# Transformer layer with per-sequence LoRA attention and low-rank expert feed-forward stage

A Trainium2 kernel in raw Bass, and a series of changes to it. Each change is traced through the code, then its result is given.

Four stages, `folding1`, `attend`, `folding2` and `forward`, run one after another on every engine inside one block, and explicit semaphore counts order the work. A float32 operand is split into an `F32R` high part, copied by the scalar engine, and a low part, subtracted by the vector or gpsimd engine; the tensor engine adds three products of the parts. In attention the loop takes 16 units of 128 tokens: step u projects unit u, computes the scores and softmax of unit u - 1, and multiplies the probabilities of unit u - 2 with the values. Scores and value products use `s_ps` in PSUM banks 4 and 5, while transposes pass through `t_ps` in banks 6 and 7. A few weights of the second fold are loaded early, in step 1; during the last steps the rest are loaded, and all are split between the attention instructions.

## The inputs

The reference program's inputs, by name, type and shape:

~~~text
x: float32 [32, 64, 1024]
itok_B_0_2: int32 [32]
itok_B_0_7: int32 [32]
L0_cond_W: float32 [1024, 1024]
L0_cond_lora_A: float32 [5, 1024, 32]
L0_cond_lora_B_w: float32 [1024, 32]
L0_attn_w_qkv: float32 [1536, 1024]
L0_attn_b_qkv: float32 [1536]
L0_attn_w_o: float32 [1024, 1024]
L0_attn_b_o: float32 [1024]
L0_cond2_W: float32 [1024, 1024]
L0_cond2_Wr: float32 [8, 1024]
L0_cond2_A: float32 [8, 16, 1024]
L0_cond2_B: float32 [8, 1024, 16]
L0_ffn_W_base: float32 [1024, 1024]
L0_ffn_b_base: float32 [1024]
L0_ffn_W_router: float32 [8, 1024]
L0_ffn_A: float32 [8, 16, 1024]
L0_ffn_B: float32 [8, 1024, 16]
~~~

## The kernel

This version passes the check below. Parts that the changes do not touch are left out, as marked.

~~~python
import numpy as np
import concourse.bass as bass
from concourse import mybir
from collections import namedtuple
from contextlib import ExitStack
F32 = mybir.dt.float32
F32R = mybir.dt.float32r
BF16 = mybir.dt.bfloat16
I32 = mybir.dt.int32
ALU = mybir.AluOpType
ACT = mybir.ActivationFunctionType
AX = mybir.AxisListType
P = 128
BATCH, SEQ, D = 32, 64, 1024
TOK = BATCH * SEQ
UNITS = TOK // P
BPU = P // SEQ
KT = D // P
HEADS, KVH, HD = 32, 8, 32
GRP = HEADS // KVH
QUADS = KVH // 4
QKV = (HEADS + 2 * KVH) * HD
QK = (HEADS + KVH) * HD
BANK = 512
NCH = QKV // BANK
LAB, LR = 5, 32
EXP, ER = 8, 16
ERS = EXP * ER
GATED = EXP + ERS
FOUT = D + GATED
FCOLS = FOUT + GATED
FCH = 256
SCALE = float(HD) ** -0.5
LORA_SCALE = 0.5
MOE_SCALE = 2.0
LANG_BIAS = 5.0
HALF = KT // 2
def need(engine, semaphore, value):
    if isinstance(value, int) and value <= 0:
        return
    engine.wait_ge(semaphore, value)
Programs = namedtuple("Programs", "sync scalar gpsimd vector tensor")
def build(nc, a):
    with ExitStack() as ctx:
        names = {}
        def sem(name):
            if name not in names:
                names[name] = ctx.enter_context(nc.semaphore(name))
            return names[name]
        a = dict(a, attn=nc.dram_tensor("attn_scratch", (UNITS, P, KT * P), F32, kind="Internal").ap())
        psum = ctx.enter_context(nc.psum_tensor("psum", [P, 8, BANK], F32))
        with ExitStack() as shared:
            _, lb1_h = (shared.enter_context(nc.sbuf_tensor(n, shape, dt)) for n, shape, dt in (
                ("slots_0_1", [P, 2, D], F32), ("lb_h", [P, KT, P], F32R)))
        ring = ctx.enter_context(nc.sbuf_tensor("ring", [P, 4, D], F32))
        with ExitStack() as shared:
            _, x1, x1_out, a_raw, index = (shared.enter_context(nc.sbuf_tensor(n, shape, dt)) for n, shape, dt in (
                ("x_place", [P, 2, D], F32), ("x1", [P, D], F32), ("x1_out", [P, D], F32),
                ("a_raw", [P, BPU, KT, LR], F32), ("index", [1, BATCH], I32)))
        with ExitStack() as shared:
            _, wo_raw = (shared.enter_context(nc.sbuf_tensor(n, shape, F32)) for n, shape in (
                ("c_h_place", [P, 4, D]), ("wo_raw", [P, 2, D])))
        c = ctx.enter_context(nc.sbuf_tensor("c_high_low", [P, 2, 2, KT, FCH], F32R))
# ... lines 64 to 72 left out
        with nc.Block() as block:
# ... lines 74 to 81 left out
            @block.gpsimd
            def _(pool):
                for stage in (folding1, attend, folding2, forward):
                    stage.gpsimd(pool)
# ... lines 86 to 93 left out
def halves(c, b):
    flat = c[:, b, :, :].rearrange("p k c -> p (k c)")
    return flat[:, 0:D], flat[:, D:2 * D]
def by_tile(flat):
    return flat.rearrange("p (k t) -> p k t", k=KT)
class Fold:
    TILES = KT + 1
    GROUP = 3
    SETS = ((0, 1, 2), (5, 6, 7))
    FIRST = 4
# ... lines 104 to 156 left out
    def high_half(self, act, ch, e, h):
        act.wait_ge(self.chunk_loaded[h], 16 * (ch + 1))
        act.activation(self.c_h[:, self.buffer(e), self.half(h), :], self.raw_chunk(h), ACT.Copy).then_inc(self.chunk_high, 1)
    def high_chunk(self, act, ch, e):
        for h in range(2):
            self.high_half(act, ch, e, h)
    def high_w(self, act, k):
        act.wait_ge(self.w_loaded[k], 16)
        act.activation(self.w_h[:, k, :], self.w_raw[k], ACT.Copy).then_inc(self.w_high, 1)
    def high_lora(self, act):
        act.wait_ge(self.lb_loaded, 16)
        act.wait_ge(self.w_low, KT)
        for r in range(0, self.high_cols, self.lr):
            last = act.activation(self.lb_h[:, :, r:r + self.lr], self.lb_raw, ACT.Copy)
        last.then_inc(self.lb_high, 1)
    def high_out(self, act, i, j, e, width, src):
        dst = self.out_h(i, j, e, width) if i < KT else self.lora_h(j, e, width)
        act.activation(dst, src, ACT.Copy).then_inc(self.out_high, 1)
    def copy_side(self, act, ch, e, i, width):
        act.wait_ge(self.done, ch * self.TILES + i + 1)
        if i >= self.GROUP:
            act.wait_ge(self.out_low, ch * self.TILES + i + 1 - self.GROUP)
        act.activation(self.sums[:, i % self.GROUP, 0:width], self.tile_ps(e, i, 2 * width)[:, width:2 * width], ACT.Copy).then_inc(self.copied, 1)
    def high_first(self, act):
        for i in range(self.TILES):
# ... lines 182 to 185 left out
    def high_later(self, act, beside_last, before_end=None):
        def step(j, e, width, last):
            ch = 2 * j + e
            for i in range(self.TILES):
                if last and before_end and i == self.TILES - self.GROUP:
                    before_end()
                if last and self.sums is not None:
                    if i % self.GROUP == 0:
                        for n in range(i, i + self.GROUP):
                            self.copy_side(act, ch, e, n, width)
                    act.wait_ge(self.summed, i + 1)
                else:
                    act.wait_ge(self.done, ch * self.TILES + i + 1)
                self.high_out(act, i, j, e, width, self.tile(e, i, width, last))
                if i == 0:
                    if last:
                        beside_last(act)
                    else:
                        self.high_chunk(act, ch + 1, 1 - e)
        self.later_chunks(act, step)
    def low_half(self, dve, ch, e, h):
        dve.wait_ge(self.chunk_high, 2 * ch + h + 1)
        high = self.c_h[:, self.buffer(e), self.half(h), :]
        dve.tensor_tensor(self.c_l[:, self.buffer(e), self.half(h), :], self.raw_chunk(h), high.bitcast(F32), ALU.subtract).then_inc(self.chunk_low, 1)
    def low_chunk(self, dve, ch, e):
        for h in range(2):
            self.low_half(dve, ch, e, h)
    def low_lora(self, dve):
# ... lines 214 to 219 left out
        else:
            low = self.lb_l[:, :, :]
        dve.tensor_tensor(low, self.lb_raw, high, ALU.subtract).then_inc(self.lb_low, 1)
    def low_out(self, dve, i, j, e, width, src):
        pairs = [(self.out_l(i, j, e, width), self.out_h(i, j, e, width), src)] if i < KT else self.lora_l(j, e, width, src)
# ... lines 225 to 231 left out
    def low_later(self, dve, before_end=None):
        def step(j, e, width, last):
            ch = 2 * j + e
            for i in range(self.TILES):
                if last and before_end and i == self.TILES - self.GROUP:
                    before_end()
                if last and self.sums is not None and i % self.GROUP == 0:
                    for n in range(i, i + self.GROUP):
                        self.add_up(dve, e, n, width)
                dve.wait_ge(self.out_high, ch * self.TILES + i + 1)
                self.low_out(dve, i, j, e, width, self.tile(e, i, width, last))
                if i == 0 and not last:
                    self.low_chunk(dve, ch + 1, 1 - e)
        self.later_chunks(dve, step)
    def add_up(self, dve, e, i, width):
        dve.wait_ge(self.copied, i + 1)
        total = self.sums[:, i % self.GROUP, 0:width]
        dve.tensor_tensor(total, self.tile_ps(e, i, width), total, ALU.add).then_inc(self.summed, 1)
    def low_w(self, dve, k):
        dve.wait_ge(self.w_high, k + 1)
        dve.tensor_tensor(self.w_l[:, k, :], self.w_raw[k], self.w_h[:, k, :].bitcast(F32), ALU.subtract).then_inc(self.w_low, 1)
    def products(self, pe, out, i, k, e, width, start, only=None, beside=False):
        cols = slice(i * P, (i + 1) * P)
        sh, sl = (self.w_h[:, k, cols], self.w_l[:, k, cols]) if i < KT else (self.lb_h[:, k, :], self.lb_l[:, k, :])
        ch, cl = (c[:, self.buffer(e), k, 0:width] for c in (self.c_h, self.c_l))
        if beside:
            both = self.c[:, :, self.buffer(e), k, 0:width]
# ... lines 259 to 268 left out
        return mm
    def first(self, pe, k):
        if k % HALF == 0:
            pe.wait_ge(self.chunk_low, k // HALF + 1)
        for n in range(3):
            if n == 0:
                pe.wait_ge(self.w_high, k + 1)
            elif n == 2:
                pe.wait_ge(self.w_low, k + 1)
            for i in range(KT):
                self.products(pe, self.first_ps(i), i, k, 0, FCH, k == 0 and i < self.FIRST, n)
# ... lines 280 to 284 left out
        def step(j, e, width, last):
            ch = 2 * j + e
            for g in range(0, self.TILES, self.GROUP):
                for k in range(KT):
                    if g == 0 and k % HALF == 0:
                        pe.wait_ge(self.chunk_low, 2 * ch + k // HALF + 1)
                    for i in range(g, g + self.GROUP):
                        if k == 0 and not (isinstance(ch, int) and ch == 1 and g == 0):
                            pe.wait_ge(self.out_low, ch * self.TILES + i + 1 - 2 * self.GROUP)
                        beside = last and self.sums is not None
                        mm = self.products(pe, self.tile_ps(e, i, 2 * width if beside else width), i, k, e, width, k == 0, beside=beside)
                    if last and g + self.GROUP == self.TILES and k < KT - 1:
                        mm.then_inc(self.w_free, 1)
        self.later_chunks(pe, step)
def fold_qkv(nc, a, sem, keep, psum, ring, c, lb_h):
    def sb(name, shape, dt=F32R, stack=keep):
        return stack.enter_context(nc.sbuf_tensor(name, shape, dt))
    with nc.sbuf_tensor("w_raw", [P, KT, D], F32) as raw:
# ... lines 303 to 316 left out
    def up(j, e, w):
        return pb[:, bass.ds((2 * j + e) * FCH, w)]
# ... lines 319 to 326 left out
def folding_qkv(fold, sem, begin_next):
# ... lines 328 to 342 left out
        def step(j, e, width, last):
            fold.load_next_chunk(sp, 2 * j + e)
        fold.later_chunks(sp, step)
    def scalar(act):
        act.wait_ge(lead_in, 16)
        act.activation(high[:, 0:1, :], raw[:, 0:1, :], ACT.Copy).then_inc(lead_high, 1)
        act.wait_ge(w0_in, 16)
        act.activation(fold.w_h[:, 0, left], fold.w_raw[0][:, left], ACT.Copy).then_inc(w0_high, 1)
        act.wait_ge(fold.w_loaded[0], 16)
        act.activation(fold.w_h[:, 0, right], fold.w_raw[0][:, right], ACT.Copy).then_inc(fold.w_high, 1)
        act.wait_ge(fold.chunk_loaded[0], 16)
        act.activation(high[:, 1:HALF, :], raw[:, 1:HALF, :], ACT.Copy).then_inc(fold.chunk_high, 1)
        for k in range(1, KT):
            if k == 2:
# ... lines 357 to 361 left out
        fold.high_later(act, begin_next)
    def gpsimd(pool):
        pass
    def vector(dve):
        dve.wait_ge(lead_high, 1)
        dve.tensor_tensor(low[:, 0:1, :], raw[:, 0:1, :], high[:, 0:1, :].bitcast(F32), ALU.subtract).then_inc(lead_low, 1)
        fold.low_w(dve, 0)
        dve.wait_ge(fold.chunk_high, 1)
        dve.tensor_tensor(low[:, 1:HALF, :], raw[:, 1:HALF, :], high[:, 1:HALF, :].bitcast(F32), ALU.subtract).then_inc(fold.chunk_low, 1)
        for k in range(1, KT):
            if k == 2:
# ... lines 373 to 378 left out
    def lead(pe):
        pe.wait_ge(lead_high, 1)
        pe.wait_ge(w0_high, 1)
        for n in range(3):
            if n == 1:
                pe.wait_ge(lead_low, 1)
            elif n == 2:
                pe.wait_ge(fold.w_low, 1)
            for i in range(KT):
                if n == 0 and i == KT // 2:
# ... lines 389 to 402 left out
def attention(nc, a, sem, keep, psum, ring, c_h, c_l, a_raw, index, fold1, fold2):
    def sb(name, shape, dt=F32):
        return keep.enter_context(nc.sbuf_tensor(name, shape, dt))
# ... lines 406 to 413 left out
    NH = HEADS + KVH
# ... lines 415 to 422 left out
    smax, ssum, sinv = (sb(n, [P, BPU, 2, KVH]) for n in ("smax", "ssum", "sinv"))
    pt_h, pt_l = (sb(n, [P, QUADS, 2, 2, P], F32R) for n in ("pt_h", "pt_l"))
    attn = ring[:, 2, :].rearrange("p (k b t) -> p k b t", k=KT, b=BPU)
    cos, sin = sb("cos", [P, HD // 2]), sb("sin", [P, HD // 2])
    hmask = sb("hmask", [P, 4])
    ident = sb("ident", [P, P])
    mask_l = sb("mask_l", [P, P], BF16)
    mask_r = sb("mask_r", [P, BANK], BF16)
    mask_f = prob[:, 0, :, :, :].rearrange("p g c k -> p (g c k)")
    out = [psum[:, n, :].rearrange("p (o c) -> p o c", o=2) for n in range(2)] + [psum[:, 2, 0:FCH], psum[:, 3, 0:FCH]]
    down_ps = psum[:, 3, FCH:FCH + BPU * LR]
    s_ps, t_ps = psum[:, 4:6, :], psum[:, 6:8, :]
    low_ps = t_ps[:, 1, 0:P]
    const_in, index_in, mask_ready = sem("const_in"), sem("index_in"), sem("mask_ready")
    x_in = [sem("x_in0"), sem("x_in1")]
    a_in = sem("a_in")
    x_high, x_low, a_high, a_low = sem("x_high"), sem("x_low"), sem("a_high"), sem("a_low")
    half_done = sem("half_done")
    low_copied, low_t, low_high, low_ready = sem("low_copied"), sem("low_t"), sem("low_high"), sem("low_ready")
    qkv_done, qkv_out = sem("qkv_done"), sem("qkv_out")
    bank_out, low_done = sem("bank_out"), sem("low_done")
    rot_re, rot_im, rotated = sem("rot_re"), sem("rot_im"), sem("rotated")
    qk_t, qk_high, qk_low = sem("qk_t"), sem("qk_high"), sem("qk_low")
    k_out, k_high, k_low = sem("k_out"), sem("k_high"), sem("k_low")
    v_high, v_low, vb_zero, vb_high, vb_low = (sem(n) for n in ("v_high", "v_low", "vb_zero", "vb_high", "vb_low"))
    s_done, s_max, s_sub, s_exp, s_sum, s_inv, s_norm = (
        sem(n) for n in ("s_done", "s_max", "s_sub", "s_exp", "s_sum", "s_inv", "s_norm"))
    pt_done, pt_high, pt_low = sem("pt_done"), sem("pt_high"), sem("pt_low")
    pv_done, pv_out, stored = sem("pv_done"), sem("pv_out"), sem("attn_stored")
    consts = [(b_bc[:, :], a["b_qkv"].partition_broadcast(P)), (cos[:, :], a["cos"]), (sin[:, :], a["sin"]),
              (hmask[:, :], a["hmask"]), (ident[:, :], a["ident"]), (mask_f[:, BANK:BANK + P], a["mask_l"]),
              (mask_f[:, 0:BANK], a["mask_r"])]
    def k_tiles():
        return keys[:, :].rearrange("p (n t) -> p n t", t=SEQ)
    def q_ps(turn, at, n):
        return t_ps[:, turn, at * P:(at + n) * P].rearrange("p (n b t) -> p n b t", n=n, b=BPU)
    def diag(vb, b, h):
        flat = vb[h * SEQ:(h + 1) * SEQ, b, :, :, :, :].rearrange("p q j c d -> p q (j c d)")
        return flat.rearrange("p q (m d) -> p q m d", d=HD)[:, :, h:h + 7:6, :]
    TURNS = [(0, ["k0", "k1", 0, 1]), (1, [2, 3, 4, 5]), (0, [6, 7])]
    def steps(engine, step):
        step(0, True, False, False, True)
        step(1, True, True, False, True)
        with engine.Fori(2, UNITS - 1) as u:
            step(u, True, True, True, True)
        step(UNITS - 1, True, True, True, False)
        step(UNITS, False, True, True, False)
        step(UNITS + 1, False, False, True, False)
    def ks(half):
        return slice(half * HALF, (half + 1) * HALF)
    def sync(sp):
# ... lines 474 to 477 left out
        def load_a(u):
            need(sp, a_low, u)
            for b in range(BPU):
                lab = sp.value_load(index[0:1, bass.ds(u * BPU + b, 1)], min_val=0, max_val=LAB - 1)
                sp.dma_start(a_raw[:, b, :, :], a["lora_a"][bass.ds(lab, 1), :, :, :].rearrange("o p k r -> (o p) k r")).then_inc(a_in, 16)
        def step(u, main, score, value, nxt):
            w = u - 2
            if nxt:
                load_x(u + 1)
                load_a(u + 1)
            if score and not value:
                sp.wait_ge(fold2.chunk_low, 2)
                for k in range(fold2.early):
                    fold2.load_w(sp, k)
            if score and not main:
                sp.wait_ge(half_done, 2 * UNITS)
                for k in range(fold2.early, KT):
                    fold2.load_w(sp, k)
                sp.wait_ge(x_low, 2 * UNITS)
                fold2.load_lora(sp)
                sp.wait_ge(fold2.w_low, fold2.early)
                for h in range(2):
                    fold2.load_chunk(sp, 1, h)
            if value:
                sp.wait_ge(pv_out, 2 * w + 2)
                sp.dma_start(a["attn"][bass.ds(w, 1), :, :].rearrange("o p c -> (o p) c"),
                             attn[:, :, :, :].rearrange("p k b t -> p (k b t)")).then_inc(stored, 16)
# ... lines 505 to 507 left out
        sp.wait_ge(fold1.done, fold1.TILES * (fold1.chunks - 1))
        sp.dma_start(index[:, :], a["labeler"]).then_inc(index_in, 16)
        sp.wait_ge(index_in, 16)
        load_a(0)
        sp.wait_ge(fold1.done, fold1.TILES * fold1.chunks)
        for dst, src in consts:
            sp.dma_start(dst, src).then_inc(const_in, 16)
        for h in range(2):
            fold2.load_chunk(sp, 0, h)
        steps(sp, step)
        sp.wait_ge(stored, 16 * UNITS)
    def high_x(act, u, half):
        act.wait_ge(x_in[half], 16 * (u + 1))
        need(act, half_done, 2 * u + half - 1)
        act.activation(x_h[:, ks(half), :], x_raw[:, ks(half), :], ACT.Copy).then_inc(x_high, 1)
    def high_a(act, u):
        act.wait_ge(a_in, 32 * (u + 1))
        need(act, low_done, u)
        act.activation(a_h[:, :, :].rearrange("p k (b r) -> p b k r", b=BPU), a_raw[:, :, :, :], ACT.Copy).then_inc(a_high, 1)
    def begin(act):
        high_x(act, 0, 0)
        high_a(act, 0)
        high_x(act, 0, 1)
    def scalar(act):
        def queries(v, turn, at, n0, n1):
            return act.activation(q_h[:, :, n0:n1, :].rearrange("p b n t -> p n b t"), q_ps(turn, at, n1 - n0), ACT.Copy)
        def values_out(w, b):
            act.wait_ge(pv_done, 2 * w + b + 1)
            if b == 0:
                need(act, stored, 16 * w)
            act.activation(attn[:, :, b, :], s_ps[:, b, :].rearrange("p (k t) -> p k t", k=KT), ACT.Copy).then_inc(pv_out, 1)
        def probs_high(w, b):
            act.wait_ge(pt_done, 2 * w + b + 1)
            act.activation(pt_h[:, :, :, :, :].rearrange("p q j g t -> p q (j g t)"), t_ps[:, :, :], ACT.Copy).then_inc(pt_high, 1)
        def exp_scores(v, b, sums):
            act.wait_ge(s_sub, 2 * v + b + 1)
            if sums:
                for g in range(2):
                    for c in range(KVH):
                        last = act.activation(prob[:, 0, g, c, :], prob[:, 0, g, c, :], ACT.Exp, scale=SCALE, accum_out=ssum[:, 0, g, c:c + 1])
            else:
                last = act.activation(prob[:, b, :, :, :], prob[:, b, :, :, :], ACT.Exp, scale=SCALE)
            last.then_inc(s_exp, 1)
        def step(u, main, score, value, nxt):
            v, w = u - 1, u - 2
            if value:
                probs_high(w, 0)
            if score:
                act.wait_ge(qkv_out, v + 1)
                act.activation(v_hl[:, 0, :, :, :, :].rearrange("p q j h d -> p (q j h d)"), qkv[:, QK:QKV], ACT.Copy).then_inc(v_high, 1)
            if value:
                if score and not main:
# ... lines 560 to 571 left out
            if score:
                act.wait_ge(qk_t, 3 * v + 1)
                need(act, k_low, v)
                act.activation(keys[:, :], t_ps[:, 0, 0:QUADS * P], ACT.Copy).then_inc(k_out, 1)
                queries(v, 0, 2, 0, 2).then_inc(qk_high, 1)
                act.wait_ge(qk_t, 3 * v + 2)
                queries(v, 1, 0, 2, 6).then_inc(qk_high, 1)
                act.wait_ge(k_out, v + 1)
                for c in range(4):
                    act.activation(k_h[:, :, :, c, :].rearrange("p q b t -> p (q b) t"), k_tiles(), ACT.Copy, scale=hmask[:, c:c + 1]).then_inc(k_high, 1)
                act.wait_ge(qk_t, 3 * v + 3)
                queries(v, 0, 0, 6, 8).then_inc(qk_high, 1)
# ... lines 584 to 592 left out
            if nxt:
                high_x(act, u + 1, 0)
            if score:
                if not main:
                    fold2.high_w(act, 5)
                    fold2.high_w(act, 6)
                exp_scores(v, 0, main)
                if not main:
                    fold2.high_w(act, 7)
                exp_scores(v, 1, False)
            if main:
                act.wait_ge(low_done, u + 1)
                for b in range(BPU):
                    rows = slice(b * SEQ, (b + 1) * SEQ)
                    last = act.activation(low4[rows, :, :], down_ps[rows, b * LR:(b + 1) * LR].unsqueeze(1).to_broadcast([SEQ, 4, LR]), ACT.Copy, scale=LORA_SCALE)
                last.then_inc(low_copied, 1)
                act.wait_ge(low_t, u + 1)
                act.activation(lows[:, :], low_ps, ACT.Copy).then_inc(low_high, 1)
            if nxt:
                high_a(act, u + 1)
                high_x(act, u + 1, 1)
            elif main:
                act.wait_ge(half_done, 2 * UNITS)
                fold2.high_w(act, 0)
        act.wait_ge(const_in, 16 * len(consts))
        act.activation(mask_r[:, :], mask_f[:, 0:BANK], ACT.Copy)
        act.activation(mask_l[:, :], mask_f[:, BANK:BANK + P], ACT.Copy).then_inc(mask_ready, 1)
        fold2.high_chunk(act, 0, 0)
        steps(act, step)
    def gpsimd(pool):
        def split_x(u, half):
            pool.wait_ge(x_high, 2 * u + half + 1)
            pool.tensor_tensor(x_l[:, ks(half), :], x_raw[:, ks(half), :], x_h[:, ks(half), :].bitcast(F32), ALU.subtract).then_inc(x_low, 1)
        def split_a(u):
            pool.wait_ge(a_high, u + 1)
            pool.tensor_tensor(a_l[:, :, :].rearrange("p k (b r) -> p b k r", b=BPU), a_raw[:, :, :, :],
                               a_h[:, :, :].bitcast(F32).rearrange("p k (b r) -> p b k r", b=BPU), ALU.subtract).then_inc(a_low, 1)
        def normalise(v, b):
            pool.wait_ge(s_inv, 2 * v + b + 1)
            rows = prob[:, b, :, :, :].rearrange("p g c k -> p (g c) k")
            pool.tensor_tensor(rows, rows, sinv[:, b, :, :].rearrange("p g c -> p (g c)").unsqueeze(2).to_broadcast([P, 2 * KVH, SEQ]),
                               ALU.mult).then_inc(s_norm, 1)
        def step(u, main, score, value, nxt):
            v = u - 1
            if score:
                pool.wait_ge(rot_re, v + 1)
                pool.tensor_tensor(roped[:, :, :, 0], roped[:, :, :, 0], rot_t[:, 0, :, :], ALU.subtract).then_inc(rotated, 1)
                pool.wait_ge(rot_im, v + 1)
                pool.tensor_tensor(roped[:, :, :, 1], roped[:, :, :, 1], rot_t[:, 1, :, :], ALU.add).then_inc(rotated, 1)
            if nxt:
                split_x(u + 1, 0)
            if score:
                normalise(v, 0)
            if nxt:
                split_a(u + 1)
                split_x(u + 1, 1)
            if score:
                normalise(v, 1)
        split_x(0, 0)
        split_a(0)
        split_x(0, 1)
        pool.wait_ge(fold1.done, fold1.TILES * fold1.chunks)
        pool.memset(vb_h[:, :, :, :, :, :].bitcast(F32), 0.0).then_inc(vb_zero, 1)
        pool.memset(vb_l[:, :, :, :, :, :].bitcast(F32), 0.0).then_inc(vb_zero, 1)
        steps(pool, step)
    def vector(dve):
# ... lines 659 to 663 left out
        def probs_low(w, b):
            dve.wait_ge(pt_high, 2 * w + b + 1)
            dve.tensor_tensor(pt_l[:, :, :, :, :].rearrange("p q j g t -> p q (j g t)"), t_ps[:, :, :],
                              pt_h[:, :, :, :, :].bitcast(F32).rearrange("p q j g t -> p q (j g t)"), ALU.subtract).then_inc(pt_low, 1)
        def queries(v, turn, at, n0, n1):
            dve.tensor_tensor(q_l[:, :, n0:n1, :].rearrange("p b n t -> p n b t"), q_ps(turn, at, n1 - n0),
                              q_h[:, :, n0:n1, :].bitcast(F32).rearrange("p b n t -> p n b t"), ALU.subtract).then_inc(qk_low, 1)
        def flat(b):
            return prob[:, b, :, :, :].rearrange("p g c k -> p (g c) k")
        def row(t, b):
            return t[:, b, :, :].rearrange("p g c -> p (g c)")
        def inverse_sum(v, b, summed=False):
            dve.wait_ge(s_exp, 2 * v + b + 1)
            if not summed:
                dve.tensor_reduce(row(ssum, b), flat(b), AX.X, ALU.add).then_inc(s_sum, 1)
                dve.wait_ge(s_sum, UNITS + b if isinstance(v, int) and v == UNITS - 1 else v + 1)
            dve.reciprocal(row(sinv, b), row(ssum, b)).then_inc(s_inv, 1)
        def step(u, main, score, value, nxt):
            v, w = u - 1, u - 2
            if value:
                if score and not main:
                    fold2.low_w(dve, 0)
                probs_low(w, 0)
            if score:
                dve.wait_ge(qkv_out, v + 1)
                dve.wait_ge(const_in, 16 * len(consts))
                need(dve, rotated, 2 * v)
                need(dve, qk_t, 3 * v)
                rotate(v, 0)
                rotate(v, 1)
                dve.wait_ge(v_high, v + 1)
                dve.tensor_tensor(v_hl[:, 1, :, :, :, :].rearrange("p q j h d -> p (q j h d)"), qkv[:, QK:QKV],
                                  v_hl[:, 0, :, :, :, :].rearrange("p q j h d -> p (q j h d)").bitcast(F32), ALU.subtract).then_inc(v_low, 1)
            if value and not score:
                inverse_sum(w, 1)
                fold2.low_w(dve, 7)
                fold2.low_lora(dve)
            if score and not main:
                fold2.low_w(dve, 1)
            if value:
                probs_low(w, 1)
            if score and not main:
                fold2.low_w(dve, 2)
                fold2.low_w(dve, 3)
            if value and not score:
                fold2.low_chunk(dve, 1, 1)
            if score:
                dve.wait_ge(qk_high, 3 * v + 1)
                queries(v, 0, 2, 0, 2)
# ... lines 713 to 724 left out
                for b in range(BPU):
                    for h in range(2):
                        last = dve.tensor_copy(diag(vb_l, b, h), v_hl[b * SEQ:(b + 1) * SEQ, 1, :, :, h, :].bitcast(F32))
                last.then_inc(vb_low, 1)
                if not main:
                    fold2.low_w(dve, 4)
                scores = s_ps[:, :, :].rearrange("p g (c k) -> p (g c) k", k=SEQ)
                def less_max(b):
                    dve.wait_ge(s_done, 2 * v + b + 1)
                    dve.tensor_reduce(row(smax, b), scores, AX.X, ALU.max).then_inc(s_max, 1)
                    dve.wait_ge(s_max, 2 * v + b + 1)
                    dve.tensor_tensor(flat(b), scores, row(smax, b).unsqueeze(2).to_broadcast([P, 2 * KVH, SEQ]), ALU.subtract).then_inc(s_sub, 1)
                less_max(0)
                if main:
                    less_max(1)
                    inverse_sum(v, 0, True)
                else:
                    fold2.low_w(dve, 5)
                    inverse_sum(v, 0)
                    fold2.low_w(dve, 6)
                    less_max(1)
            if score and main:
                inverse_sum(v, 1)
            if main:
                dve.wait_ge(low_high, u + 1)
                rows = slice(2 * LR, 3 * LR)
                dve.tensor_tensor(lows[rows, :], low_ps[rows, :], lows[rows, :].bitcast(F32), ALU.subtract).then_inc(low_ready, 1)
                need(dve, v_high, u)
                need(dve, v_low, u)
                need(dve, rot_im, u)
                dve.wait_ge(const_in, 16 * len(consts))
                for n in range(NCH):
                    dve.wait_ge(qkv_done, NCH * u + n + 1)
                    to, bias = (t[:, n * BANK:(n + 1) * BANK].rearrange("p (o c) -> p o c", o=2) for t in (qkv, b_bc))
                    dve.tensor_tensor(to, out[n] if n < NCH - 1 else psum[:, 2:4, 0:FCH], bias, ALU.add).then_inc(bank_out if n < NCH - 1 else qkv_out, 1)
        fold2.low_chunk(dve, 0, 0)
        steps(dve, step)
    def tensor(pe):
        PASSES = ((x_h, w_h), (x_h, w_l), (x_l, w_h))
# ... lines 764 to 774 left out
        def project(u, k, part):
# ... lines 776 to 779 left out
            if isinstance(u, int) and u == 0 and part == 0:
                pe.wait_ge(fold1.out_low, (fold1.chunks - 1) * fold1.TILES + max(k + 1, 2 * fold1.GROUP))
            for n, p in parts(k)[part]:
                first = k == 0 and p == 0
# ... lines 784 to 790 left out
                if k == KT - 1 and n == 3 and p == len(PASSES) - 1:
                    mm.then_inc(low_done, 1)
            if k == KT - 1 and part == 0:
                transpose_down(u)
# ... lines 795 to 808 left out
                mm.then_inc(qk_t, 1)
        def scores(v, b):
            if b == 0:
                pe.wait_ge(qk_low, 3 * v + 3)
                pe.wait_ge(k_low, v + 1)
                need(pe, pv_out, 2 * v)
            else:
                pe.wait_ge(s_sub, 2 * v + 1)
            for g in range(2):
                pe.matmul(s_ps[:, g, :], mask_l[:, :], mask_r[:, :], start=True, stop=False)
                for q in range(QUADS):
                    o = s_ps[:, g, q * 4 * SEQ:(q + 1) * 4 * SEQ]
                    cols = slice(q * GRP + 2 * g, q * GRP + 2 * g + 2)
                    for n, (qq, kk) in enumerate(((q_h, k_h), (q_h, k_l), (q_l, k_h))):
                        mm = pe.matmul(o, qq[:, b, cols, :].rearrange("p g t -> p (g t)"), kk[:, q, b, :, :].rearrange("p c t -> p (c t)"),
                                       start=False, stop=q == QUADS - 1 and n == 2)
            mm.then_inc(s_done, 1)
        def transpose_p(v, b):
            pe.wait_ge(s_norm, 2 * v + b + 1)
            if b == 1:
                pe.wait_ge(pt_low, 2 * v + 1)
            for q in range(QUADS):
                for j in range(2):
                    for g in range(2):
                        at = (j * 2 + g) * P
                        c = q * 4 + j * 2
                        mm = pe.transpose(t_ps[:, q, at:at + P], prob[:, b, g, c:c + 2, :].rearrange("p c k -> p (c k)"), ident[:, :])
            mm.then_inc(pt_done, 1)
        def attend(v, b):
            pe.wait_ge(pt_high, 2 * v + b + 1)
            if b == 0:
                pe.wait_ge(vb_high, v + 1)
                pe.wait_ge(vb_low, v + 1)
                pe.wait_ge(s_sub, 2 * v + 2)
            n = 0
            for vv, pp in ((vb_h, pt_h), (vb_l, pt_h), (vb_h, pt_l)):
                if pp is pt_l:
                    pe.wait_ge(pt_low, 2 * v + b + 1)
                for q in range(QUADS):
                    for j in range(2):
                        mm = pe.matmul(s_ps[:, b, q * 4 * SEQ:(q + 1) * 4 * SEQ], vv[:, b, q, j, :, :].rearrange("p c d -> p (c d)"),
                                       pp[:, q, j, :, :].rearrange("p g t -> p (g t)"), start=n == 0, stop=pp is pt_l and j == 1, skip_group_check=True)
                        n += 1
            mm.then_inc(pv_done, 1)
        def transpose_down(u):
            if isinstance(u, int) and u == 0:
                pe.wait_ge(const_in, 16 * len(consts))
                pe.wait_ge(mask_ready, 1)
                pe.wait_ge(fold1.out_low, fold1.chunks * fold1.TILES)
            pe.wait_ge(low_copied, u + 1)
            pe.transpose(low_ps, low4[:, :, :].rearrange("p n r -> p (n r)"), ident[:, :]).then_inc(low_t, 1)
        def up(u):
            pe.wait_ge(low_ready, u + 1)
            for n in range(4):
                cols = pb[:, n * BANK:(n + 1) * BANK].rearrange("p (o c) -> p o c", o=2) if n < 2 else pb[:, (n + 2) * FCH:(n + 3) * FCH]
                mm = pe.matmul(out[n], lows[:, :], cols, start=False, stop=True, skip_group_check=True)
                if n != 2:
                    mm.then_inc(qkv_done, 1)
        BESIDE = {(0, 0): [(transpose_p, 2, 0)], (1, 0): [(attend, 2, 0), (transpose_p, 2, 1)],
                  (2, 1): [(attend, 2, 1), (transpose_qk, 1, (0, 1))], (3, 1): [(transpose_qk, 1, (2,))],
                  (4, 0): [(scores, 1, 0)], (5, 1): [(scores, 1, 1)]}
        BESIDE_FIRST = {(3, 1): [(transpose_qk, 1, (0, 1))], (4, 1): [(transpose_qk, 1, (2,))],
                        (5, 0): [(scores, 1, 0)], (6, 1): [(scores, 1, 1)]}
        def last_values():
            v = UNITS - 1
            transpose_p(v, 0)
            fold2.first(pe, KT - 2)
            attend(v, 0)
            fold2.first(pe, KT - 1)
            transpose_p(v, 1)
            pe.wait_ge(pv_out, 2 * v + 1)
            fold2.first_lora(pe)
            attend(v, 1)
        def step(u, main, score, value, nxt):
            if not main and not score:
                last_values()
                return
            for k in range(KT):
                for part in range(3):
                    for what, back, which in (BESIDE_FIRST if score and not value else BESIDE).get((k, part), []):
                        if (back == 1 and score) or (back == 2 and value):
                            what(u - back, which)
                    if main:
                        project(u, k, part)
                if not main and k < KT - 2:
                    if k == 0:
                        pe.wait_ge(qkv_out, UNITS)
                    fold2.first(pe, k)
            if main:
                up(u)
# ... lines 899 to 901 left out
def fold_ffn(nc, a, sem, keep, psum, ring, c, wo_raw):
    def sb(name, shape, dt=F32R):
        return keep.enter_context(nc.sbuf_tensor(name, shape, dt))
    early = [wo_raw[:, 1, :], ring[:, 0, :], ring[:, 1, :]]
    with nc.sbuf_tensor("w2_raw", [P, KT - len(early), D], F32) as raw:
# ... lines 907 to 915 left out
    def up(g):
        return lambda j, e, w: g[:, bass.ds((2 * j + e) * FCH, w)]
# ... lines 918 to 922 left out
def folding_ffn(fold, begin_next, first_weights):
    def sync(sp):
        def step(j, e, width, last):
            if j > 0:
                fold.load_next_chunk(sp, 2 * j + e)
        fold.later_chunks(sp, step)
    def scalar(act):
        fold.high_first(act)
        fold.high_later(act, begin_next, lambda: first_weights[0](act))
    def gpsimd(pool):
        pass
    def vector(dve):
# ... lines 935 to 939 left out
WEIGHTS = KT + 3
# ... lines 941 to 956 left out
def feed_forward(nc, a, sem, keep, psum, ring, c_h, c_l, wo_raw, x1, x1_out, fold2):
    def sb(name, shape, dt=F32):
        return keep.enter_context(nc.sbuf_tensor(name, shape, dt))
# ... lines 960 to 999 left out
    FIRST = 4
    ROUTE_STEPS = 13
# ... lines 1002 to 1006 left out
    def steps(engine, step):
        step(0, True, False, True)
        with engine.Fori(1, UNITS - 1) as u:
            step(u, True, True, True)
        step(UNITS - 1, True, True, False)
        step(UNITS, False, True, False)
    def ks(half):
        return slice(half * HALF, (half + 1) * HALF)
    def sync(sp):
# ... lines 1016 to 1018 left out
        load_tokens(sp, sem, a, ring, 0)
        sp.wait_ge(fold2.w_low, KT)
        for dst, src in consts:
            sp.dma_start(dst, src).then_inc(consts_in, 16)
        for n in range(WEIGHTS):
# ... lines 1024 to 1028 left out
            else:
                sp.wait_ge(w_low, n - 3 if n < KT else n - 1)
            dst, src = weight_piece(ring, wo_raw, a, n)
            sp.dma_start(dst, src).then_inc(w_in[at], 16)
        def step(u, main, gating, nxt):
            v = u - 1
            if nxt:
                for half in range(2):
                    sp.wait_ge(at_low, 2 * u + half + 1)
                    load_attn(sp, sem, a, ring, u + 1, half)
                sp.wait_ge(x1_ready, 2 * u + 2)
                load_tokens(sp, sem, a, ring, u + 1)
            if gating and main:
                sp.wait_ge(out_ready, 2 * v + 2)
                sp.dma_start(a["out"][bass.ds(v, 1), :, :].rearrange("o p d -> (o p) d"), x1_out[:, :]).then_inc(out_stored, 16)
            elif gating:
                for n in range(2):
                    cols = slice(n * BANK, (n + 1) * BANK)
                    sp.wait_ge(out_ready, 2 * v + n + 1)
                    sp.dma_start(a["out"][v, :, cols], x1_out[:, cols]).then_inc(out_stored, 16)
# ... lines 1049 to 1077 left out
        def step(u, main, gating, nxt):
            v = u - 1
            if gating:
                gated(v, 0)
                gated(v, 1)
            if main:
                for half in range(2):
                    act.wait_ge(x1_t, 2 * u + half + 1)
                    act.activation(x1t_h[:, ks(half), :].rearrange("p k t -> p (k t)"), x_ps[:, half, :], ACT.Copy).then_inc(x1_high, 1)
                    if not gating:
                        high_weight(act, KT + half)
                if not gating:
                    high_weight(act, WEIGHTS - 1)
            if nxt:
                high_attn(act, u + 1, 0)
                high_attn(act, u + 1, 1)
# ... lines 1094 to 1096 left out
    def gpsimd(pool):
        def split_attn(u, half):
            pool.wait_ge(at_high, 2 * u + half + 1)
            pool.tensor_tensor(at_l[:, ks(half), :], at_raw[:, ks(half), :], at_h[:, ks(half), :].bitcast(F32), ALU.subtract).then_inc(at_low, 1)
        def bias_x(u):
            pool.wait_ge(x_in, 16 * (u + 1))
            pool.tensor_tensor(x_raw, x_raw, bo_bc[:, :], ALU.add).then_inc(x_bias, 1)
        def step(u, main, gating, nxt):
            if main:
                pool.wait_ge(x1_ready, 2 * u + 2)
                need(pool, out_stored, 16 * u)
                pool.tensor_tensor(x1_out[:, :], x1[:, :], bb_bc[:, :], ALU.add).then_inc(x1_biased, 1)
            if nxt:
                split_attn(u + 1, 0)
                split_attn(u + 1, 1)
                bias_x(u + 1)
        pool.wait_ge(consts_in, 16 * len(consts))
        split_attn(0, 0)
        split_attn(0, 1)
        bias_x(0)
        steps(pool, step)
# ... lines 1118 to 1174 left out
        def step(u, main, gating, nxt):
            v = u - 1
            if gating:
                route(v, 0)
            if main:
                residual(u, 0)
            if gating:
                route(v, 1)
            if main:
                split_x1(u, 0)
                residual(u, 1)
                if not gating:
                    low_weight(dve, KT)
            if gating:
                dve.wait_ge(x1_biased, v + 1)
                for n in range(2):
                    cols = slice(n * BANK, (n + 1) * BANK)
                    dve.wait_ge(base_done, 2 * v + n + 1)
                    dve.tensor_tensor(x1_out[:, cols], b_ps[:, n, :], x1_out[:, cols], ALU.add).then_inc(out_ready, 1)
            if main:
                split_x1(u, 1)
            if main and not gating:
                for n in range(KT + 1, WEIGHTS):
                    low_weight(dve, n)
# ... lines 1199 to 1282 left out
        def step(u, main, gating, nxt):
            v = u - 1
            if not main:
                return
            for k in range(KT):
                if gating and k == 6:
                    transpose_z(v, 0)
                if main:
                    project(u, 0, k)
                    if not gating and k < HALF:
                        project(u, 1, k)
            if gating:
                second_up(v)
            for k in range(KT):
                if k == 6:
                    if gating:
                        transpose_z(v, 1)
                    if main:
                        transpose_x1(u, 0)
                if main and (gating or k >= HALF):
                    project(u, 1, k)
            if gating:
                last_up(v)
            if main:
                transpose_x1(u, 1)
                if isinstance(u, int) and u == 0:
                    pe.wait_ge(fold2.out_low, fold2.chunks * fold2.TILES)
                if nxt:
                    forward(u)
                else:
                    forward_last(u)
# ... lines 1314 to 1316 left out
def kernel(**inputs):
# ... lines 1318 to 1321 left out
    tensors = {n: nc.dram_tensor(f"in_{n}", v.shape, mybir.dt.from_np(v.dtype), kind="ExternalInput").ap() for n, v in arrays.items()}
    tensors["out"] = nc.dram_tensor("out", (UNITS, P, D), F32, kind="ExternalOutput").ap()
# ... lines 1324 to 1377 left out
~~~

## The check

Each version is built for the chip and then run in the instruction-level simulator with its race detector on. The run must end, and the outputs must be finite and agree with the reference within bounds. A version can fail by a data race (a PSUM bank conflict among them), a semaphore race, a deadlock, NaN or inf, wrong values, a read of memory that it has not written, or a refusal by the build. The simulator fills memory that was never written with NaN and refuses most reads of bytes that still belong to an earlier tile.

## Change 1, to the kernel above

~~~diff
--- before.py
+++ after.py
@@ -426,14 +426,13 @@
     cos, sin = sb("cos", [P, HD // 2]), sb("sin", [P, HD // 2])
     hmask = sb("hmask", [P, 4])
     ident = sb("ident", [P, P])
-    mask_l = sb("mask_l", [P, P], BF16)
-    mask_r = sb("mask_r", [P, BANK], BF16)
-    mask_f = prob[:, 0, :, :, :].rearrange("p g c k -> p (g c k)")
+    hidden = sb("hidden", [P, SEQ])
     out = [psum[:, n, :].rearrange("p (o c) -> p o c", o=2) for n in range(2)] + [psum[:, 2, 0:FCH], psum[:, 3, 0:FCH]]
     down_ps = psum[:, 3, FCH:FCH + BPU * LR]
     s_ps, t_ps = psum[:, 4:6, :], psum[:, 6:8, :]
+    scores_ps = (s_ps, t_ps)
     low_ps = t_ps[:, 1, 0:P]
-    const_in, index_in, mask_ready = sem("const_in"), sem("index_in"), sem("mask_ready")
+    const_in, index_in = sem("const_in"), sem("index_in")
     x_in = [sem("x_in0"), sem("x_in1")]
     a_in = sem("a_in")
     x_high, x_low, a_high, a_low = sem("x_high"), sem("x_low"), sem("a_high"), sem("a_low")
@@ -445,13 +444,13 @@
     qk_t, qk_high, qk_low = sem("qk_t"), sem("qk_high"), sem("qk_low")
     k_out, k_high, k_low = sem("k_out"), sem("k_high"), sem("k_low")
     v_high, v_low, vb_zero, vb_high, vb_low = (sem(n) for n in ("v_high", "v_low", "vb_zero", "vb_high", "vb_low"))
-    s_done, s_max, s_sub, s_exp, s_sum, s_inv, s_norm = (
-        sem(n) for n in ("s_done", "s_max", "s_sub", "s_exp", "s_sum", "s_inv", "s_norm"))
+    s_done, s_masked, s_max, s_sub, s_exp, s_sum, s_inv, s_norm = (
+        sem(n) for n in ("s_done", "s_masked", "s_max", "s_sub", "s_exp", "s_sum", "s_inv", "s_norm"))
     pt_done, pt_high, pt_low = sem("pt_done"), sem("pt_high"), sem("pt_low")
     pv_done, pv_out, stored = sem("pv_done"), sem("pv_out"), sem("attn_stored")
     consts = [(b_bc[:, :], a["b_qkv"].partition_broadcast(P)), (cos[:, :], a["cos"]), (sin[:, :], a["sin"]),
-              (hmask[:, :], a["hmask"]), (ident[:, :], a["ident"]), (mask_f[:, BANK:BANK + P], a["mask_l"]),
-              (mask_f[:, 0:BANK], a["mask_r"])]
+              (hmask[:, :], a["hmask"]), (ident[:, :], a["ident"])]
+    consts += [(hidden[b * SEQ:(b + 1) * SEQ, :], a["mask_r"][0:SEQ, 0:SEQ]) for b in range(BPU)]
     def k_tiles():
         return keys[:, :].rearrange("p (n t) -> p n t", t=SEQ)
     def q_ps(turn, at, n):
@@ -615,8 +614,6 @@
                 act.wait_ge(half_done, 2 * UNITS)
                 fold2.high_w(act, 0)
         act.wait_ge(const_in, 16 * len(consts))
-        act.activation(mask_r[:, :], mask_f[:, 0:BANK], ACT.Copy)
-        act.activation(mask_l[:, :], mask_f[:, BANK:BANK + P], ACT.Copy).then_inc(mask_ready, 1)
         fold2.high_chunk(act, 0, 0)
         steps(act, step)
     def gpsimd(pool):
@@ -728,12 +725,14 @@
                 last.then_inc(vb_low, 1)
                 if not main:
                     fold2.low_w(dve, 4)
-                scores = s_ps[:, :, :].rearrange("p g (c k) -> p (g c) k", k=SEQ)
                 def less_max(b):
+                    scores = scores_ps[b].rearrange("p g (c k) -> p (g c) k", k=SEQ)
                     dve.wait_ge(s_done, 2 * v + b + 1)
-                    dve.tensor_reduce(row(smax, b), scores, AX.X, ALU.max).then_inc(s_max, 1)
+                    dve.tensor_tensor(flat(b), scores, hidden[:, :].unsqueeze(1).to_broadcast([P, 2 * KVH, SEQ]), ALU.add).then_inc(s_masked, 1)
+                    dve.wait_ge(s_masked, 2 * v + b + 1)
+                    dve.tensor_reduce(row(smax, b), flat(b), AX.X, ALU.max).then_inc(s_max, 1)
                     dve.wait_ge(s_max, 2 * v + b + 1)
-                    dve.tensor_tensor(flat(b), scores, row(smax, b).unsqueeze(2).to_broadcast([P, 2 * KVH, SEQ]), ALU.subtract).then_inc(s_sub, 1)
+                    dve.tensor_tensor(flat(b), flat(b), row(smax, b).unsqueeze(2).to_broadcast([P, 2 * KVH, SEQ]), ALU.subtract).then_inc(s_sub, 1)
                 less_max(0)
                 if main:
                     less_max(1)
@@ -812,16 +811,13 @@
                 pe.wait_ge(qk_low, 3 * v + 3)
                 pe.wait_ge(k_low, v + 1)
                 need(pe, pv_out, 2 * v)
-            else:
-                pe.wait_ge(s_sub, 2 * v + 1)
             for g in range(2):
-                pe.matmul(s_ps[:, g, :], mask_l[:, :], mask_r[:, :], start=True, stop=False)
                 for q in range(QUADS):
-                    o = s_ps[:, g, q * 4 * SEQ:(q + 1) * 4 * SEQ]
+                    o = scores_ps[b][:, g, q * 4 * SEQ:(q + 1) * 4 * SEQ]
                     cols = slice(q * GRP + 2 * g, q * GRP + 2 * g + 2)
                     for n, (qq, kk) in enumerate(((q_h, k_h), (q_h, k_l), (q_l, k_h))):
                         mm = pe.matmul(o, qq[:, b, cols, :].rearrange("p g t -> p (g t)"), kk[:, q, b, :, :].rearrange("p c t -> p (c t)"),
-                                       start=False, stop=q == QUADS - 1 and n == 2)
+                                       start=n == 0, stop=n == 2)
             mm.then_inc(s_done, 1)
         def transpose_p(v, b):
             pe.wait_ge(s_norm, 2 * v + b + 1)
@@ -839,7 +835,7 @@
             if b == 0:
                 pe.wait_ge(vb_high, v + 1)
                 pe.wait_ge(vb_low, v + 1)
-                pe.wait_ge(s_sub, 2 * v + 2)
+                pe.wait_ge(s_masked, 2 * v + 1)
             n = 0
             for vv, pp in ((vb_h, pt_h), (vb_l, pt_h), (vb_h, pt_l)):
                 if pp is pt_l:
@@ -853,8 +849,8 @@
         def transpose_down(u):
             if isinstance(u, int) and u == 0:
                 pe.wait_ge(const_in, 16 * len(consts))
-                pe.wait_ge(mask_ready, 1)
                 pe.wait_ge(fold1.out_low, fold1.chunks * fold1.TILES)
+            need(pe, s_masked, 2 * u)
             pe.wait_ge(low_copied, u + 1)
             pe.transpose(low_ps, low4[:, :, :].rearrange("p n r -> p (n r)"), ident[:, :]).then_inc(low_t, 1)
         def up(u):
@@ -866,9 +862,9 @@
                     mm.then_inc(qkv_done, 1)
         BESIDE = {(0, 0): [(transpose_p, 2, 0)], (1, 0): [(attend, 2, 0), (transpose_p, 2, 1)],
                   (2, 1): [(attend, 2, 1), (transpose_qk, 1, (0, 1))], (3, 1): [(transpose_qk, 1, (2,))],
-                  (4, 0): [(scores, 1, 0)], (5, 1): [(scores, 1, 1)]}
+                  (4, 0): [(scores, 1, 0)], (5, 0): [(scores, 1, 1)]}
         BESIDE_FIRST = {(3, 1): [(transpose_qk, 1, (0, 1))], (4, 1): [(transpose_qk, 1, (2,))],
-                        (5, 0): [(scores, 1, 0)], (6, 1): [(scores, 1, 1)]}
+                        (5, 0): [(scores, 1, 0)], (6, 0): [(scores, 1, 1)]}
         def last_values():
             v = UNITS - 1
             transpose_p(v, 0)
~~~

The change moves the attention mask from a matmul on the tensor engine to a vector add of `hidden`, and puts the second sequence's scores in `t_ps`. Two things are to be checked: whether `hidden` gives every score row the mask that the matmul gave, and whether `transpose_p` writes `t_ps` only after `less_max(1)` has read its scores there, in the last unit too.

`hidden` is loaded by two entries of `consts`, `hidden[b * SEQ:(b + 1) * SEQ, :]` for b = 0 and 1, both from `a["mask_r"][0:SEQ, 0:SEQ]`. Queries are read as `(g t)`, so score row p is token p mod 64 and both halves need one block. The broadcast repeats it over 16 key groups, and `const_in` at 16 * 7 covers both loads. Layout and order hold; the mask's values are set outside the printed lines.

The add in `less_max(1)` reads banks 6 and 7. With `main` it precedes `inverse_sum(v, 0, True)`, so `s_inv` and then `s_norm` follow it.

In the last unit, v = 15, `inverse_sum(v, 0)` comes first. It brings `s_inv` to 31, `normalise(15, 0)` brings `s_norm` to 31, and `transpose_p(15, 0)` waits for nothing more. The last `w_low` wait in front of it, 6, is met by `fold2.low_w(dve, 5)`. The add stands behind `fold2.low_w(dve, 6)`, so the transposes may write bank 6 while it reads. The Trainium skill's page "PSUM — Partial Sum Buffer" states that such accesses collide and corrupt data.

Verdict: it fails with a data race.

Result: the version failed with a data race.

~~~text
PsumBankConflict: PSUM bank conflict (core 0): PE WRITE(psum) and the earlier DVE READ(psum) both use PSUM bank 6, partitions 0-31, and nothing orders them: the earlier instruction is DVE instruction #578 and engine PE is only synchronized with DVE instructions through #576. Two engines may not access one 2048-byte PSUM bank within the same 32-partition quadrant at the same time, reads included and whether or not their bytes overlap (here partitions 0-127 on DVE and 0-127 on PE): the bank is one single-ported RAM per partition and the hardware does not arbitrate. On trn2 the NEFF runs to completion and NRT reports TRAINIUM_NC_ERROR_TYPE_PSUM_COLLISION (NRT_EXEC_COMPLETED_WITH_ERR, code 1004), a colliding read can return corrupted data and a colliding Activation or DVE write is mostly dropped; measured for every pairing of a PE write, an Activation read or write and a DVE read or write in one block, clean across quadrants and across banks. Order the two with a semaphore wait, or put them on different banks. (neuron-cc's scheduler fences such pairs, in a pass concourse does not run; Tile serializes the accesses to each PSUM bank.)
[cut]
~~~

## Change 2, to the kernel above

~~~diff
--- before.py
+++ after.py
@@ -426,14 +426,13 @@
     cos, sin = sb("cos", [P, HD // 2]), sb("sin", [P, HD // 2])
     hmask = sb("hmask", [P, 4])
     ident = sb("ident", [P, P])
-    mask_l = sb("mask_l", [P, P], BF16)
-    mask_r = sb("mask_r", [P, BANK], BF16)
-    mask_f = prob[:, 0, :, :, :].rearrange("p g c k -> p (g c k)")
+    hidden = sb("hidden", [P, SEQ])
     out = [psum[:, n, :].rearrange("p (o c) -> p o c", o=2) for n in range(2)] + [psum[:, 2, 0:FCH], psum[:, 3, 0:FCH]]
     down_ps = psum[:, 3, FCH:FCH + BPU * LR]
     s_ps, t_ps = psum[:, 4:6, :], psum[:, 6:8, :]
+    scores_ps = (s_ps, t_ps)
     low_ps = t_ps[:, 1, 0:P]
-    const_in, index_in, mask_ready = sem("const_in"), sem("index_in"), sem("mask_ready")
+    const_in, index_in = sem("const_in"), sem("index_in")
     x_in = [sem("x_in0"), sem("x_in1")]
     a_in = sem("a_in")
     x_high, x_low, a_high, a_low = sem("x_high"), sem("x_low"), sem("a_high"), sem("a_low")
@@ -445,13 +444,13 @@
     qk_t, qk_high, qk_low = sem("qk_t"), sem("qk_high"), sem("qk_low")
     k_out, k_high, k_low = sem("k_out"), sem("k_high"), sem("k_low")
     v_high, v_low, vb_zero, vb_high, vb_low = (sem(n) for n in ("v_high", "v_low", "vb_zero", "vb_high", "vb_low"))
-    s_done, s_max, s_sub, s_exp, s_sum, s_inv, s_norm = (
-        sem(n) for n in ("s_done", "s_max", "s_sub", "s_exp", "s_sum", "s_inv", "s_norm"))
+    s_done, s_masked, s_max, s_sub, s_exp, s_sum, s_inv, s_norm = (
+        sem(n) for n in ("s_done", "s_masked", "s_max", "s_sub", "s_exp", "s_sum", "s_inv", "s_norm"))
     pt_done, pt_high, pt_low = sem("pt_done"), sem("pt_high"), sem("pt_low")
     pv_done, pv_out, stored = sem("pv_done"), sem("pv_out"), sem("attn_stored")
     consts = [(b_bc[:, :], a["b_qkv"].partition_broadcast(P)), (cos[:, :], a["cos"]), (sin[:, :], a["sin"]),
-              (hmask[:, :], a["hmask"]), (ident[:, :], a["ident"]), (mask_f[:, BANK:BANK + P], a["mask_l"]),
-              (mask_f[:, 0:BANK], a["mask_r"])]
+              (hmask[:, :], a["hmask"]), (ident[:, :], a["ident"])]
+    consts += [(hidden[b * SEQ:(b + 1) * SEQ, :], a["mask_r"][0:SEQ, 0:SEQ]) for b in range(BPU)]
     def k_tiles():
         return keys[:, :].rearrange("p (n t) -> p n t", t=SEQ)
     def q_ps(turn, at, n):
@@ -615,8 +614,6 @@
                 act.wait_ge(half_done, 2 * UNITS)
                 fold2.high_w(act, 0)
         act.wait_ge(const_in, 16 * len(consts))
-        act.activation(mask_r[:, :], mask_f[:, 0:BANK], ACT.Copy)
-        act.activation(mask_l[:, :], mask_f[:, BANK:BANK + P], ACT.Copy).then_inc(mask_ready, 1)
         fold2.high_chunk(act, 0, 0)
         steps(act, step)
     def gpsimd(pool):
@@ -728,21 +725,23 @@
                 last.then_inc(vb_low, 1)
                 if not main:
                     fold2.low_w(dve, 4)
-                scores = s_ps[:, :, :].rearrange("p g (c k) -> p (g c) k", k=SEQ)
                 def less_max(b):
+                    scores = scores_ps[b].rearrange("p g (c k) -> p (g c) k", k=SEQ)
                     dve.wait_ge(s_done, 2 * v + b + 1)
-                    dve.tensor_reduce(row(smax, b), scores, AX.X, ALU.max).then_inc(s_max, 1)
+                    dve.tensor_tensor(flat(b), scores, hidden[:, :].unsqueeze(1).to_broadcast([P, 2 * KVH, SEQ]), ALU.add).then_inc(s_masked, 1)
+                    dve.wait_ge(s_masked, 2 * v + b + 1)
+                    dve.tensor_reduce(row(smax, b), flat(b), AX.X, ALU.max).then_inc(s_max, 1)
                     dve.wait_ge(s_max, 2 * v + b + 1)
-                    dve.tensor_tensor(flat(b), scores, row(smax, b).unsqueeze(2).to_broadcast([P, 2 * KVH, SEQ]), ALU.subtract).then_inc(s_sub, 1)
+                    dve.tensor_tensor(flat(b), flat(b), row(smax, b).unsqueeze(2).to_broadcast([P, 2 * KVH, SEQ]), ALU.subtract).then_inc(s_sub, 1)
                 less_max(0)
                 if main:
                     less_max(1)
                     inverse_sum(v, 0, True)
                 else:
+                    less_max(1)
                     fold2.low_w(dve, 5)
                     inverse_sum(v, 0)
                     fold2.low_w(dve, 6)
-                    less_max(1)
             if score and main:
                 inverse_sum(v, 1)
             if main:
@@ -812,16 +811,13 @@
                 pe.wait_ge(qk_low, 3 * v + 3)
                 pe.wait_ge(k_low, v + 1)
                 need(pe, pv_out, 2 * v)
-            else:
-                pe.wait_ge(s_sub, 2 * v + 1)
             for g in range(2):
-                pe.matmul(s_ps[:, g, :], mask_l[:, :], mask_r[:, :], start=True, stop=False)
                 for q in range(QUADS):
-                    o = s_ps[:, g, q * 4 * SEQ:(q + 1) * 4 * SEQ]
+                    o = scores_ps[b][:, g, q * 4 * SEQ:(q + 1) * 4 * SEQ]
                     cols = slice(q * GRP + 2 * g, q * GRP + 2 * g + 2)
                     for n, (qq, kk) in enumerate(((q_h, k_h), (q_h, k_l), (q_l, k_h))):
                         mm = pe.matmul(o, qq[:, b, cols, :].rearrange("p g t -> p (g t)"), kk[:, q, b, :, :].rearrange("p c t -> p (c t)"),
-                                       start=False, stop=q == QUADS - 1 and n == 2)
+                                       start=n == 0, stop=n == 2)
             mm.then_inc(s_done, 1)
         def transpose_p(v, b):
             pe.wait_ge(s_norm, 2 * v + b + 1)
@@ -853,8 +849,8 @@
         def transpose_down(u):
             if isinstance(u, int) and u == 0:
                 pe.wait_ge(const_in, 16 * len(consts))
-                pe.wait_ge(mask_ready, 1)
                 pe.wait_ge(fold1.out_low, fold1.chunks * fold1.TILES)
+            need(pe, s_masked, 2 * u)
             pe.wait_ge(low_copied, u + 1)
             pe.transpose(low_ps, low4[:, :, :].rearrange("p n r -> p (n r)"), ident[:, :]).then_inc(low_t, 1)
         def up(u):
@@ -866,9 +862,9 @@
                     mm.then_inc(qkv_done, 1)
         BESIDE = {(0, 0): [(transpose_p, 2, 0)], (1, 0): [(attend, 2, 0), (transpose_p, 2, 1)],
                   (2, 1): [(attend, 2, 1), (transpose_qk, 1, (0, 1))], (3, 1): [(transpose_qk, 1, (2,))],
-                  (4, 0): [(scores, 1, 0)], (5, 1): [(scores, 1, 1)]}
+                  (4, 0): [(scores, 1, 0)], (5, 0): [(scores, 1, 1)]}
         BESIDE_FIRST = {(3, 1): [(transpose_qk, 1, (0, 1))], (4, 1): [(transpose_qk, 1, (2,))],
-                        (5, 0): [(scores, 1, 0)], (6, 1): [(scores, 1, 1)]}
+                        (5, 0): [(scores, 1, 0)], (6, 0): [(scores, 1, 1)]}
         def last_values():
             v = UNITS - 1
             transpose_p(v, 0)
~~~

The change replaces the mask matmul by a vector add of `hidden`, puts the second sequence's scores in `t_ps`, and moves the last unit's `less_max(1)` before `inverse_sum(v, 0)`. Two things are to be checked: whether `s_norm` orders `transpose_p(v, 0)` after the vector engine's read of scores in `t_ps`, and whether `scores(v, 1)` overwrites `t_ps` only after its queries and keys are read.

The vector engine reads the scores in `t_ps` once, in the add of `less_max(1)`, and then waits for `s_masked` at 2v + 2 before its reduce. In both branches `less_max(1)` now precedes the reciprocal of b = 0, which raises `s_inv` to 2v + 1. `normalise(v, 0)` waits for that count and raises `s_norm` to 2v + 1, the count `transpose_p(v, 0)` waits for. For v = 15 these are 32, 31 and 31, so the transposes follow the read.

`scores(v, 1)` stands behind `scores(v, 0)` on the tensor queue, hence behind its waits for `qk_low` at 3v + 3 and `k_low` at v + 1. The three vector `queries` raise `qk_low` themselves, so their reads of `t_ps` are complete. The scalar reads of the queries and keys in `t_ps` are the instructions that write `q_h` and `keys`. The last of them, `queries(v, 0, 0, 6, 8)`, follows `act.wait_ge(k_out, v + 1)`, and the kernel above already reads `q_h` and `k_h` under these same two waits. The second sequence's scores therefore land on banks that these readers have left, and the new wait for `s_masked` at 2u, which is 2v + 2, holds `transpose_down(u)` behind the add.

Verdict: it passes the check.

Result: the version passed the check.

## Change 3, on top of change 2

~~~diff
--- before.py
+++ after.py
@@ -247,8 +247,10 @@
         dve.wait_ge(self.copied, i + 1)
         total = self.sums[:, i % self.GROUP, 0:width]
         dve.tensor_tensor(total, self.tile_ps(e, i, width), total, ALU.add).then_inc(self.summed, 1)
-    def low_w(self, dve, k):
+    def low_w(self, dve, k, after_other=False):
         dve.wait_ge(self.w_high, k + 1)
+        if after_other:
+            dve.wait_ge(self.w_low, k)
         dve.tensor_tensor(self.w_l[:, k, :], self.w_raw[k], self.w_h[:, k, :].bitcast(F32), ALU.subtract).then_inc(self.w_low, 1)
     def products(self, pe, out, i, k, e, width, start, only=None, beside=False):
         cols = slice(i * P, (i + 1) * P)
@@ -595,16 +597,10 @@
                 if not main:
                     fold2.high_w(act, 5)
                     fold2.high_w(act, 6)
+                    fold2.high_w(act, 7)
                 exp_scores(v, 0, main)
-                if not main:
-                    fold2.high_w(act, 7)
                 exp_scores(v, 1, False)
             if main:
-                act.wait_ge(low_done, u + 1)
-                for b in range(BPU):
-                    rows = slice(b * SEQ, (b + 1) * SEQ)
-                    last = act.activation(low4[rows, :, :], down_ps[rows, b * LR:(b + 1) * LR].unsqueeze(1).to_broadcast([SEQ, 4, LR]), ACT.Copy, scale=LORA_SCALE)
-                last.then_inc(low_copied, 1)
                 act.wait_ge(low_t, u + 1)
                 act.activation(lows[:, :], low_ps, ACT.Copy).then_inc(low_high, 1)
             if nxt:
@@ -631,6 +627,8 @@
                                ALU.mult).then_inc(s_norm, 1)
         def step(u, main, score, value, nxt):
             v = u - 1
+            if score and not main:
+                fold2.low_w(pool, 1, after_other=True)
             if score:
                 pool.wait_ge(rot_re, v + 1)
                 pool.tensor_tensor(roped[:, :, :, 0], roped[:, :, :, 0], rot_t[:, 0, :, :], ALU.subtract).then_inc(rotated, 1)
@@ -638,6 +636,10 @@
                 pool.tensor_tensor(roped[:, :, :, 1], roped[:, :, :, 1], rot_t[:, 1, :, :], ALU.add).then_inc(rotated, 1)
             if nxt:
                 split_x(u + 1, 0)
+            if score and not main:
+                fold2.low_w(pool, 5, after_other=True)
+                fold2.low_w(pool, 6)
+                fold2.low_w(pool, 7)
             if score:
                 normalise(v, 0)
             if nxt:
@@ -669,12 +671,22 @@
             return prob[:, b, :, :, :].rearrange("p g c k -> p (g c) k")
         def row(t, b):
             return t[:, b, :, :].rearrange("p g c -> p (g c)")
-        def inverse_sum(v, b, summed=False):
+        def sum_up(v, b):
             dve.wait_ge(s_exp, 2 * v + b + 1)
-            if not summed:
-                dve.tensor_reduce(row(ssum, b), flat(b), AX.X, ALU.add).then_inc(s_sum, 1)
+            dve.tensor_reduce(row(ssum, b), flat(b), AX.X, ALU.add).then_inc(s_sum, 1)
+        def inverse(v, b, summed=False):
+            if summed:
+                dve.wait_ge(s_exp, 2 * v + b + 1)
+            else:
                 dve.wait_ge(s_sum, UNITS + b if isinstance(v, int) and v == UNITS - 1 else v + 1)
             dve.reciprocal(row(sinv, b), row(ssum, b)).then_inc(s_inv, 1)
+        def low_down(u):
+            dve.wait_ge(low_done, u + 1)
+            need(dve, low_t, u)
+            for b in range(BPU):
+                rows = slice(b * SEQ, (b + 1) * SEQ)
+                last = dve.tensor_scalar(low4[rows, :, :], down_ps[rows, b * LR:(b + 1) * LR].unsqueeze(1).to_broadcast([SEQ, 4, LR]), LORA_SCALE, None, ALU.mult)
+            last.then_inc(low_copied, 1)
         def step(u, main, score, value, nxt):
             v, w = u - 1, u - 2
             if value:
@@ -692,11 +704,9 @@
                 dve.tensor_tensor(v_hl[:, 1, :, :, :, :].rearrange("p q j h d -> p (q j h d)"), qkv[:, QK:QKV],
                                   v_hl[:, 0, :, :, :, :].rearrange("p q j h d -> p (q j h d)").bitcast(F32), ALU.subtract).then_inc(v_low, 1)
             if value and not score:
-                inverse_sum(w, 1)
-                fold2.low_w(dve, 7)
+                sum_up(w, 1)
+                inverse(w, 1)
                 fold2.low_lora(dve)
-            if score and not main:
-                fold2.low_w(dve, 1)
             if value:
                 probs_low(w, 1)
             if score and not main:
@@ -736,18 +746,22 @@
                 less_max(0)
                 if main:
                     less_max(1)
-                    inverse_sum(v, 0, True)
+                    inverse(v, 0, True)
                 else:
+                    sum_up(v, 0)
+                    inverse(v, 0)
                     less_max(1)
-                    fold2.low_w(dve, 5)
-                    inverse_sum(v, 0)
-                    fold2.low_w(dve, 6)
+            if main:
+                low_down(u)
             if score and main:
-                inverse_sum(v, 1)
+                sum_up(v, 1)
             if main:
                 dve.wait_ge(low_high, u + 1)
                 rows = slice(2 * LR, 3 * LR)
                 dve.tensor_tensor(lows[rows, :], low_ps[rows, :], lows[rows, :].bitcast(F32), ALU.subtract).then_inc(low_ready, 1)
+            if score and main:
+                inverse(v, 1)
+            if main:
                 need(dve, v_high, u)
                 need(dve, v_low, u)
                 need(dve, rot_im, u)
@@ -821,7 +835,9 @@
             mm.then_inc(s_done, 1)
         def transpose_p(v, b):
             pe.wait_ge(s_norm, 2 * v + b + 1)
-            if b == 1:
+            if b == 0:
+                pe.wait_ge(s_masked, 2 * v + 2)
+            else:
                 pe.wait_ge(pt_low, 2 * v + 1)
             for q in range(QUADS):
                 for j in range(2):
@@ -835,7 +851,7 @@
             if b == 0:
                 pe.wait_ge(vb_high, v + 1)
                 pe.wait_ge(vb_low, v + 1)
-                pe.wait_ge(s_sub, 2 * v + 2)
+                pe.wait_ge(s_masked, 2 * v + 1)
             n = 0
             for vv, pp in ((vb_h, pt_h), (vb_l, pt_h), (vb_h, pt_l)):
                 if pp is pt_l:
@@ -867,10 +883,10 @@
                         (5, 0): [(scores, 1, 0)], (6, 0): [(scores, 1, 1)]}
         def last_values():
             v = UNITS - 1
+            fold2.first(pe, KT - 2)
             transpose_p(v, 0)
-            fold2.first(pe, KT - 2)
+            fold2.first(pe, KT - 1)
             attend(v, 0)
-            fold2.first(pe, KT - 1)
             transpose_p(v, 1)
             pe.wait_ge(pv_out, 2 * v + 1)
             fold2.first_lora(pe)
~~~

The change moves some `low_w` splits to gpsimd and the `low4` copy to the vector engine, and reorders the softmax sums, the last unit's products and their waits. Two things are to be checked: whether each `w_low` threshold implies that the pieces it stands for are split, and whether the `s_masked` waits keep `transpose_p` and `attend` from overwriting unread scores in `t_ps` and `s_ps`.

`fold2.first(pe, k)` waits for `w_low` at k + 1, so the count must rise in piece order. The vector engine now splits pieces 0, 2, 3 and 4, and gpsimd splits 1, 5, 6 and 7. Piece 1 waits for `w_low` at 1 and piece 5 for 5, through `after_other=True`; 6 and 7 follow on the same engine. `fold2.low_w(dve, 2)` waits only for `w_high` at 3.

Of the vector waits printed before it in this step, `rotated` at 30 and `pt_high` at 30 rest on gpsimd work of the step before, and none rests on piece 1. With piece 0 done the count is 1. If piece 2 finishes before piece 1, it makes the count 2, and `fold2.first(pe, 1)` passes its wait while `w_l[:, 1, :]` is not yet written.

The `s_masked` waits hold. `transpose_p(v, 0)` waits for 2v + 2, raised by the add that reads `t_ps` in `less_max(1)`. `attend(v, 0)` waits for 2v + 1, raised by the add that reads `s_ps`. Of the two, the split order breaks the version.

Verdict: it fails with a semaphore race.

Result: the version failed with a semaphore race.

~~~text
SemaphoreRace: DVE (I-2016) increments semaphore 114:f2_w_low from 2 to 3 and is not ordered after PE (I-4273)'s wait for it >= 2, which can be met by Pool (I-1337) (incremented it to 2) and also by this update: on hardware the wait may pass after either.
~~~

## Change 4, on top of change 2

~~~diff
--- before.py
+++ after.py
@@ -821,7 +821,9 @@
             mm.then_inc(s_done, 1)
         def transpose_p(v, b):
             pe.wait_ge(s_norm, 2 * v + b + 1)
-            if b == 1:
+            if b == 0:
+                pe.wait_ge(s_masked, 2 * v + 2)
+            else:
                 pe.wait_ge(pt_low, 2 * v + 1)
             for q in range(QUADS):
                 for j in range(2):
@@ -835,7 +837,7 @@
             if b == 0:
                 pe.wait_ge(vb_high, v + 1)
                 pe.wait_ge(vb_low, v + 1)
-                pe.wait_ge(s_sub, 2 * v + 2)
+                pe.wait_ge(s_masked, 2 * v + 1)
             n = 0
             for vv, pp in ((vb_h, pt_h), (vb_l, pt_h), (vb_h, pt_l)):
                 if pp is pt_l:
~~~

The change makes `transpose_p(v, 0)` wait for `s_masked` at `2 * v + 2`, and replaces the `s_sub` wait of `attend(v, 0)` by `s_masked` at `2 * v + 1`. Two things are to be checked: whether the vector engine has finished with `s_ps` when `attend` writes it, and whether it has finished with the scores in `t_ps` when `transpose_p` writes there.

The scores of b = 0 lie in `s_ps`, `scores_ps[0]`, and the vector engine reads them there once, in the add of `less_max(0)`. That add raises `s_masked` to 2v + 1; the reduce and the subtract after it read `flat(b)` in `prob`. The scores of b = 1 are in `t_ps`, so `less_max(1)` does not touch banks 4 and 5. `s_masked` at 2v + 1, 31 for v = 15, is thus exactly the end of the vector reads that `attend(v, 0)` must follow, and `attend(v, 1)` stands behind it on the tensor queue.

The scores in `t_ps` are read once, by the add of `less_max(1)`, which raises `s_masked` to 2v + 2. `transpose_p(v, 0)` now waits for that count besides `s_norm` at 2v + 1, and `transpose_p(v, 1)` follows it. The new wait cannot block: the add needs `s_done` at 2v + 2, and `scores(v, 1)` is issued one step before these transposes. Adds of unit v + 1 need scores issued later, so no early increment can meet either count.

Verdict: it passes the check.

Result: the version passed the check.
